# Kernel start and tail rebalanced across VectorE and GpSimd, with the attention-output matmuls reordered

A Trainium2 kernel in raw Bass, reviewed for correctness before it was run.

## The reference

~~~python
import numpy as np
import jax
import jax.numpy as jnp
def _softmax(x, axis=-1):
    return jax.nn.softmax(x, axis=axis)
def _gelu(x):
    return jax.nn.gelu(x, approximate=True)
def _silu(x):
    return jax.nn.silu(x)
def _sigmoid(x):
    return jax.nn.sigmoid(x)
def _layernorm(x, axis=-1, eps=1e-05):
    m = jnp.mean(x, axis=axis, keepdims=True)
    v = jnp.var(x, axis=axis, keepdims=True)
    return (x - m) / jnp.sqrt(v + eps)
def _scatter_add(tgt, idx, src, axis=0):
    return tgt.at[idx].add(src)
def _segment_sum(src, seg, n):
    return jax.ops.segment_sum(src, seg, n)
kernel_name = 'mk_xattn_seq_d2_seqx_r2_007d8a'
def setup_inputs(seed: int=0):
    np.random.seed(seed)
    _w = jnp.asarray
    def _rec_inputs():
        import jax
        import jax.numpy as jnp
        _rk = jax.random.key(seed)
        x = 7.22e-05 + 1 * jax.random.normal(jax.random.fold_in(_rk, 1), (16, 256, 2048), jnp.float32)
        _lenS = 256 - jax.random.randint(jax.random.fold_in(_rk, 7), (16,), 0, max(1, 256 // 4) + 1, jnp.int32)
        _lenS2 = 256 - jax.random.randint(jax.random.fold_in(_rk, 8), (16,), 0, max(1, 256 // 4) + 1, jnp.int32)
        _ctx_4096P = jax.random.normal(jax.random.fold_in(_rk, 11), (16, 16, 2048), jnp.float32)
        _ctx_4096c = jax.random.dirichlet(jax.random.fold_in(_rk, 511), 0.3 * jnp.ones((16,), jnp.float32), (16, 256))
        _ctx_4096t = jnp.einsum('bsk,bkd->bsd', _ctx_4096c, _ctx_4096P)
        _ctx_4096t = _ctx_4096t * jax.lax.rsqrt(jnp.mean(jnp.square(_ctx_4096t)) + 1e-12) * 0.953939
        ctx_4096 = 4.13588e-05 + 0.999923 * (_ctx_4096t + 0.3 * jax.random.normal(jax.random.fold_in(_rk, 611), (16, 256, 2048), jnp.float32))
        _validS = jnp.arange(256)[None, :] < _lenS[:, None]
        _validS2 = jnp.arange(256)[None, :] < _lenS2[:, None]
        _causal = jnp.tril(jnp.ones((256, 256), dtype=bool))
        mask_Bx1x4096_ff1 = jnp.where(jnp.ones((16, 1, 2048), dtype=bool), 1.0, 0.0).astype(jnp.float32)
        return (x, ctx_4096, mask_Bx1x4096_ff1)
    x, ctx_4096, mask_Bx1x4096_ff1 = _rec_inputs()
    def _L0_xattn_setup():
        import jax, jax.numpy as jnp
        import numpy as np
        NUM_HEADS = 8
        CHUNK = 64
        EPS = 1e-05
        NEG = -1000000000.0
        def _chunk_attn(q, k, v, masks, W_in, b_in, W_out, b_out):
            N, C, T = q.shape
            H, Dh = (NUM_HEADS, C // NUM_HEADS)
            nc = T // CHUNK
            Wq, Wk, Wv = jnp.split(W_in, 3, axis=0)
            bq, bk, bv = jnp.split(b_in, 3, axis=0)
            def proj(t, W, b):
                t = t.transpose(0, 2, 1) @ W.T + b
                return t.reshape(N, nc, CHUNK, H, Dh)
            qh = proj(q, Wq, bq)
            kh = proj(k, Wk, bk)
            vh = proj(v, Wv, bv)
            scale = 1.0 / jnp.sqrt(jnp.asarray(Dh, q.dtype))
            scores = jnp.einsum('bnqhd,bnkhd->bnhqk', qh, kh) * scale
            km = masks[:, 0, :].reshape(N, nc, CHUNK)
            scores = scores + jnp.where(km[:, :, None, None, :] > 0, 0.0, NEG)
            attn = jax.nn.softmax(scores, axis=-1)
            out = jnp.einsum('bnhqk,bnkhd->bnqhd', attn, vh).reshape(N, T, C)
            out = out @ W_out.T + b_out
            out = out.transpose(0, 2, 1) * masks
            return out
        key = jax.random.key(seed)
        ks = jax.random.split(key, 8)
        N, C, T = (4, 256, 2048)
        x = jax.random.normal(ks[0], (N, C, T), dtype=jnp.float32)
        q = jax.random.normal(ks[1], (N, C, T), dtype=jnp.float32)
        k = jax.random.normal(ks[2], (N, C, T), dtype=jnp.float32)
        v = jax.random.normal(ks[3], (N, C, T), dtype=jnp.float32)
        masks = jnp.ones((N, 1, T), dtype=jnp.float32)
        s = 1.0 / np.sqrt(C)
        W_in = jax.random.normal(ks[4], (3 * C, C), dtype=jnp.float32) * s
        b_in = jnp.zeros((3 * C,), dtype=jnp.float32)
        W_out = jax.random.normal(ks[5], (C, C), dtype=jnp.float32) * s
        b_out = jnp.zeros((C,), dtype=jnp.float32)
        return {'x': x, 'q': q, 'k': k, 'v': v, 'masks': masks, 'W_in': W_in, 'b_in': b_in, 'W_out': W_out, 'b_out': b_out}
    _L0_xattn_all = _L0_xattn_setup()
    _L0_xattn_in = {k: v for k, v in _L0_xattn_all.items() if k in ('W_in', 'b_in', 'W_out', 'b_out')}
    del _L0_xattn_all
    def _L1_xattn_setup():
        import jax, jax.numpy as jnp
        import numpy as np
        NUM_HEADS = 8
        CHUNK = 64
        EPS = 1e-05
        NEG = -1000000000.0
        def _chunk_attn(q, k, v, masks, W_in, b_in, W_out, b_out):
            N, C, T = q.shape
            H, Dh = (NUM_HEADS, C // NUM_HEADS)
            nc = T // CHUNK
            Wq, Wk, Wv = jnp.split(W_in, 3, axis=0)
            bq, bk, bv = jnp.split(b_in, 3, axis=0)
            def proj(t, W, b):
                t = t.transpose(0, 2, 1) @ W.T + b
                return t.reshape(N, nc, CHUNK, H, Dh)
            qh = proj(q, Wq, bq)
            kh = proj(k, Wk, bk)
            vh = proj(v, Wv, bv)
            scale = 1.0 / jnp.sqrt(jnp.asarray(Dh, q.dtype))
            scores = jnp.einsum('bnqhd,bnkhd->bnhqk', qh, kh) * scale
            km = masks[:, 0, :].reshape(N, nc, CHUNK)
            scores = scores + jnp.where(km[:, :, None, None, :] > 0, 0.0, NEG)
            attn = jax.nn.softmax(scores, axis=-1)
            out = jnp.einsum('bnhqk,bnkhd->bnqhd', attn, vh).reshape(N, T, C)
            out = out @ W_out.T + b_out
            out = out.transpose(0, 2, 1) * masks
            return out
        key = jax.random.key(seed)
        ks = jax.random.split(key, 8)
        N, C, T = (4, 256, 2048)
        x = jax.random.normal(ks[0], (N, C, T), dtype=jnp.float32)
        q = jax.random.normal(ks[1], (N, C, T), dtype=jnp.float32)
        k = jax.random.normal(ks[2], (N, C, T), dtype=jnp.float32)
        v = jax.random.normal(ks[3], (N, C, T), dtype=jnp.float32)
        masks = jnp.ones((N, 1, T), dtype=jnp.float32)
        s = 1.0 / np.sqrt(C)
        W_in = jax.random.normal(ks[4], (3 * C, C), dtype=jnp.float32) * s
        b_in = jnp.zeros((3 * C,), dtype=jnp.float32)
        W_out = jax.random.normal(ks[5], (C, C), dtype=jnp.float32) * s
        b_out = jnp.zeros((C,), dtype=jnp.float32)
        return {'x': x, 'q': q, 'k': k, 'v': v, 'masks': masks, 'W_in': W_in, 'b_in': b_in, 'W_out': W_out, 'b_out': b_out}
    _L1_xattn_all = _L1_xattn_setup()
    _L1_xattn_in = {k: v for k, v in _L1_xattn_all.items() if k in ('W_in', 'b_in', 'W_out', 'b_out')}
    del _L1_xattn_all
    return {'x': x, 'ctx_4096': ctx_4096, 'mask_Bx1x4096_ff1': mask_Bx1x4096_ff1, 'L0_xattn_W_in': _L0_xattn_in['W_in'], 'L0_xattn_b_in': _L0_xattn_in['b_in'], 'L0_xattn_W_out': _L0_xattn_in['W_out'], 'L0_xattn_b_out': _L0_xattn_in['b_out'], 'L1_xattn_W_in': _L1_xattn_in['W_in'], 'L1_xattn_b_in': _L1_xattn_in['b_in'], 'L1_xattn_W_out': _L1_xattn_in['W_out'], 'L1_xattn_b_out': _L1_xattn_in['b_out']}
def reference(x, ctx_4096, mask_Bx1x4096_ff1, L0_xattn_W_in, L0_xattn_b_in, L0_xattn_W_out, L0_xattn_b_out, L1_xattn_W_in, L1_xattn_b_in, L1_xattn_W_out, L1_xattn_b_out):
    import jax
    import jax.numpy as jnp
    def _L0_xattn_ref(x, q, k, v, masks, W_in, b_in, W_out, b_out):
        import jax, jax.numpy as jnp
        import numpy as np
        NUM_HEADS = 8
        CHUNK = 64
        EPS = 1e-05
        NEG = -1000000000.0
        def _chunk_attn(q, k, v, masks, W_in, b_in, W_out, b_out):
            N, C, T = q.shape
            H, Dh = (NUM_HEADS, C // NUM_HEADS)
            nc = T // CHUNK
            Wq, Wk, Wv = jnp.split(W_in, 3, axis=0)
            bq, bk, bv = jnp.split(b_in, 3, axis=0)
            def proj(t, W, b):
                t = t.transpose(0, 2, 1) @ W.T + b
                return t.reshape(N, nc, CHUNK, H, Dh)
            qh = proj(q, Wq, bq)
            kh = proj(k, Wk, bk)
            vh = proj(v, Wv, bv)
            scale = 1.0 / jnp.sqrt(jnp.asarray(Dh, q.dtype))
            scores = jnp.einsum('bnqhd,bnkhd->bnhqk', qh, kh) * scale
            km = masks[:, 0, :].reshape(N, nc, CHUNK)
            scores = scores + jnp.where(km[:, :, None, None, :] > 0, 0.0, NEG)
            attn = jax.nn.softmax(scores, axis=-1)
            out = jnp.einsum('bnhqk,bnkhd->bnqhd', attn, vh).reshape(N, T, C)
            out = out @ W_out.T + b_out
            out = out.transpose(0, 2, 1) * masks
            return out
        out = _chunk_attn(q, k, v, masks, W_in, b_in, W_out, b_out) + x
        mu = jnp.mean(out, axis=2, keepdims=True)
        var = jnp.mean(jnp.square(out - mu), axis=2, keepdims=True)
        return (out - mu) * jax.lax.rsqrt(var + EPS)
    def _L1_xattn_ref(x, q, k, v, masks, W_in, b_in, W_out, b_out):
        import jax, jax.numpy as jnp
        import numpy as np
        NUM_HEADS = 8
        CHUNK = 64
        EPS = 1e-05
        NEG = -1000000000.0
        def _chunk_attn(q, k, v, masks, W_in, b_in, W_out, b_out):
            N, C, T = q.shape
            H, Dh = (NUM_HEADS, C // NUM_HEADS)
            nc = T // CHUNK
            Wq, Wk, Wv = jnp.split(W_in, 3, axis=0)
            bq, bk, bv = jnp.split(b_in, 3, axis=0)
            def proj(t, W, b):
                t = t.transpose(0, 2, 1) @ W.T + b
                return t.reshape(N, nc, CHUNK, H, Dh)
            qh = proj(q, Wq, bq)
            kh = proj(k, Wk, bk)
            vh = proj(v, Wv, bv)
            scale = 1.0 / jnp.sqrt(jnp.asarray(Dh, q.dtype))
            scores = jnp.einsum('bnqhd,bnkhd->bnhqk', qh, kh) * scale
            km = masks[:, 0, :].reshape(N, nc, CHUNK)
            scores = scores + jnp.where(km[:, :, None, None, :] > 0, 0.0, NEG)
            attn = jax.nn.softmax(scores, axis=-1)
            out = jnp.einsum('bnhqk,bnkhd->bnqhd', attn, vh).reshape(N, T, C)
            out = out @ W_out.T + b_out
            out = out.transpose(0, 2, 1) * masks
            return out
        out = _chunk_attn(q, k, v, masks, W_in, b_in, W_out, b_out) + x
        mu = jnp.mean(out, axis=2, keepdims=True)
        var = jnp.mean(jnp.square(out - mu), axis=2, keepdims=True)
        return (out - mu) * jax.lax.rsqrt(var + EPS)
    x = _L0_xattn_ref(x, ctx_4096, ctx_4096, ctx_4096, mask_Bx1x4096_ff1, L0_xattn_W_in, L0_xattn_b_in, L0_xattn_W_out, L0_xattn_b_out)
    x = _L1_xattn_ref(x, ctx_4096, ctx_4096, ctx_4096, mask_Bx1x4096_ff1, L1_xattn_W_in, L1_xattn_b_in, L1_xattn_W_out, L1_xattn_b_out)
    return x
_drawn_inputs = setup_inputs
def setup_inputs(seed=0):
    import zlib
    import numpy as np
    out = dict(_drawn_inputs(seed))
    spreads = {'L0_xattn_b_in': (0.0, 0.552),
     'L0_xattn_b_out': (0.0, 0.8),
     'L1_xattn_b_in': (0.0, 0.509),
     'L1_xattn_b_out': (0.0, 0.8)}
    factors = {}
    for name, (base, spread) in spreads.items():
        noise = np.random.default_rng([zlib.crc32(name.encode()), seed]).standard_normal(out[name].shape)
        drawn = base * np.exp(spread * noise) if base else spread * noise
        out[name] = jnp.asarray(drawn.astype(out[name].dtype))
    for name, factor in factors.items():
        out[name] = (out[name] * factor).astype(out[name].dtype)
    return out
~~~

## The kernel before

This version passed the check below.

~~~python
import concourse.bass as bass
from concourse import mybir
from contextlib import ExitStack
BATCH, CH, TIME = 16, 256, 2048
HEADS, CHUNK = 8, 64
HEAD_DIM = CH // HEADS
LAYERS = 2
P = 128
KT = CH // P
BLK = 512
PAIRS = BLK // (2 * CHUNK)
CHUNKS = BLK // CHUNK
BLOCKS_PER_BATCH = TIME // BLK
BLOCKS = BATCH * BLOCKS_PER_BATCH
UNITS = BLOCKS * LAYERS
STEPS = UNITS * PAIRS
HEADS_PER_TILE = P // HEAD_DIM
SCALE = float(HEAD_DIM) ** -0.5
NEG = -1.0e9
EPS = 1.0e-5
SOFT = 4
RES_RING = 8
ATT_RING = 4
def build_attention(nc, x, ctx_in, mask, w_in_t, b_in, w_out_t, b_out, out):
    f32, f32r = mybir.dt.float32, mybir.dt.float32r
    ALU, ACT, AX = mybir.AluOpType, mybir.ActivationFunctionType, mybir.AxisListType
    ctx_blocks = ctx_in.rearrange("n (k p) (b t) -> n b p k t", p=P, t=BLK)
    x_blocks = x.rearrange("n (k p) (b t) -> n b p k t", p=P, t=BLK)
    out_blocks = out.rearrange("n (k p) (b t) -> n b p k t", p=P, t=BLK)
    mask_rows = mask.rearrange("n o (b t) -> n b (o t)", t=BLK)
    mask_keys = mask.rearrange("n o (b p c k) -> n b c (o p) k", p=PAIRS, c=2, k=CHUNK)
    with ExitStack() as es:
        def sb(name, shape, dt=f32):
            return es.enter_context(nc.sbuf_tensor(name, shape, dt))
        def pb(name):
            return es.enter_context(nc.psum_tensor(name, [P, 512], f32))
        def sem(name):
            return es.enter_context(nc.semaphore(name))
        w_in_hi = [sb(f"w_in_hi{l}", [P, KT, 3 * CH], f32r) for l in range(LAYERS)]
        w_in_lo = [sb(f"w_in_lo{l}", [P, KT, 3 * CH], f32r) for l in range(LAYERS)]
        w_out_hi = [sb(f"w_out_hi{l}", [P, KT, CH], f32r) for l in range(LAYERS)]
        w_out_lo = [sb(f"w_out_lo{l}", [P, KT, CH], f32r) for l in range(LAYERS)]
        bias_in = sb("bias_in", [P, LAYERS, 3 * KT])
        bias_q = sb("bias_q", [P, LAYERS, KT])
        bias_out = sb("bias_out", [P, LAYERS, KT])
        ident = sb("ident", [P, P])
        ctx_raw = sb("ctx_raw", [P, KT, BLK])
        ctx_hi = sb("ctx_hi", [P, KT, BLK], f32r)
        ctx_lo = sb("ctx_lo", [P, KT, BLK], f32r)
        x_raw = sb("x_raw", [P, KT, BLK])
        q_sb = [sb(f"q{l}", [P, KT, BLK]) for l in range(LAYERS)]
        k_sb = [sb(f"k{l}", [P, KT, CHUNKS, HEADS_PER_TILE, CHUNK]) for l in range(LAYERS)]
        v_sb = [sb(f"v{l}", [P, PAIRS, 2, CH // 2]) for l in range(LAYERS)]
        soft = [sb(f"soft{j}", [P, HEADS, CHUNK]) for j in range(SOFT)]
        softT = [sb(f"softT{j}", [P, HEADS // 2, P]) for j in range(2)]
        top = sb("top", [P, SOFT, HEADS])
        total = sb("total", [P, SOFT, HEADS])
        inv_total = sb("inv_total", [P, SOFT, HEADS])
        o_hi = sb("o_hi", [P, KT, BLK], f32r)
        o_lo = sb("o_lo", [P, KT, BLK], f32r)
        mask0 = sb("mask0", [P, BLK])
        mask1 = sb("mask1", [P, BLK])
        mask_bc = [mask0, mask1]
        key_mask = sb("key_mask", [P, PAIRS, CHUNK])
        key_neg = sb("key_neg", [P, PAIRS, CHUNK])
        masked_out = sb("masked_out", [P, KT, BLK])
        res = sb("res", [P, RES_RING, KT, BLK])
        att1 = sb("att1", [P, ATT_RING, KT, BLK])
        stats = [sb(f"stats{l}", [P, KT, BLOCKS_PER_BATCH, 6]) for l in range(LAYERS)]
        mean_var = [sb(f"mean_var{l}", [P, KT, 2]) for l in range(LAYERS)]
        var_eps = sb("var_eps", [P, LAYERS, KT])
        rstd = sb("rstd", [P, LAYERS, KT])
        minus_half = sb("minus_half", [P, LAYERS, KT])
        scores = [pb("scores0"), pb("scores1")]
        proj = [pb("proj0"), pb("proj1")]
        probsT = [pb("probsT0"), pb("probsT1")]
        att = [pb("att0"), pb("att1_ps")]
        stage = res[:, :, :, :].rearrange("p a k t -> p (a k t)")
        PER_LAYER = KT * 3 * CH + KT * CH
        w_in_raw = [stage[:, l * PER_LAYER:l * PER_LAYER + KT * 3 * CH].rearrange("p (k n) -> p k n", k=KT)
                    for l in range(LAYERS)]
        w_out_raw = [stage[:, l * PER_LAYER + KT * 3 * CH:(l + 1) * PER_LAYER].rearrange("p (k n) -> p k n", k=KT)
                     for l in range(LAYERS)]
        w_loaded, bias_loaded = [sem(f"w_loaded{k}") for k in range(4)], sem("bias_loaded")
        ctx_loaded, x_loaded, keymask_loaded = sem("ctx_loaded"), sem("x_loaded"), sem("keymask_loaded")
        mask_loaded = [sem("mask0_loaded"), sem("mask1_loaded")]
        out_stored = sem("out_stored")
        keys_zeroed, ident_ready, consts_ready = sem("keys_zeroed"), sem("ident_ready"), sem("consts_ready")
        w_hi_ready, w_lo_ready, bias_q_ready = sem("w_hi_ready"), sem("w_lo_ready"), sem("bias_q_ready")
        q_filled, k_filled, v_filled, w_filled = sem("q_filled"), sem("k_filled"), sem("v_filled"), sem("w_filled")
        scores_filled, probsT_filled, att_filled = sem("scores_filled"), sem("probsT_filled"), sem("att_filled")
        q_stored, k_stored, v_stored, o_hi_stored = sem("q_stored"), sem("k_stored"), sem("v_stored"), sem("o_hi_stored")
        ctx_hi_ready, exp_done, softT_stored = sem("ctx_hi_ready"), sem("exp_done"), sem("softT_stored")
        masked, topped, shifted = sem("masked"), sem("topped"), sem("shifted")
        totalled, inverted = sem("totalled"), sem("inverted")
        o_lo_stored, w_taken, key_neg_ready = sem("o_lo_stored"), sem("w_taken"), sem("key_neg_ready")
        stats_done, aggregated, var_ready = sem("stats_done"), sem("aggregated"), sem("var_ready")
        norm0_done, norm1_done = sem("norm0_done"), sem("norm1_done")
        divided, x_added, res1_added = sem("divided"), sem("x_added"), sem("res1_added")
        ctx_lo_ready, rstd_ready = sem("ctx_lo_ready"), sem("rstd_ready")
        pe_waited, dve_waited = sem("pe_waited"), sem("dve_waited")
        block = es.enter_context(nc.Block())
        def exists(index, count):
            return not isinstance(index, int) or 0 <= index < count
        def reached(eng, semaphore, count):
            if not (isinstance(count, int) and count <= 0):
                eng.wait_ge(semaphore, count)
        @block.sync
        def _(sp):
            def at(blocks, i):
                return blocks[i // BLOCKS_PER_BATCH, i % BLOCKS_PER_BATCH]
            def load_ctx(i):
                sp.dma_start(ctx_raw[:], at(ctx_blocks, i)).then_inc(ctx_loaded, 16)
            def load_key_mask(i):
                for c in range(2):
                    sp.dma_start(key_mask[c * CHUNK:(c + 1) * CHUNK], at(mask_keys, i)[c].partition_broadcast(CHUNK))\
                      .then_inc(keymask_loaded, 16)
            def load_mask(l, i):
                sp.dma_start(mask_bc[l][:], at(mask_rows, i).partition_broadcast(P)).then_inc(mask_loaded[l], 16)
            def store_out(i):
                sp.wait_ge(norm1_done, i + 1)
                sp.dma_start(at(out_blocks, i), res[:, i % RES_RING]).then_inc(out_stored, 16)
            def sp_block(r, norm1=False):
                reached(sp, x_added, r)
                sp.dma_start(x_raw[:], at(x_blocks, r)).then_inc(x_loaded, 16)
                if exists(r + 2, BLOCKS):
                    sp.wait_ge(key_neg_ready, r + 2)
                    load_key_mask(r + 2)
                sp.wait_ge(w_taken, 4 * r + 2)
                load_mask(1, r)
                if exists(r + 1, BLOCKS):
                    load_mask(0, r + 1)
                if norm1:
                    store_out(r - RES_RING)
                if exists(r + 3, BLOCKS):
                    sp.wait_ge(ctx_lo_ready, r + 3)
                    load_ctx(r + 3)
            load_ctx(0)
            for l in range(LAYERS):
                sp.dma_start(w_in_raw[l], w_in_t[l].rearrange("(k p) n -> p k n", p=P)).then_inc(w_loaded[l], 16)
            for l in range(LAYERS):
                sp.dma_start(bias_in[:, l], b_in[l]).then_inc(bias_loaded, 16)
                sp.dma_start(bias_out[:, l], b_out[l]).then_inc(bias_loaded, 16)
            load_key_mask(0)
            for l in range(LAYERS):
                sp.dma_start(w_out_raw[l], w_out_t[l].rearrange("(k p) n -> p k n", p=P)).then_inc(w_loaded[2 + l], 16)
            load_mask(0, 0)
            sp.wait_ge(key_neg_ready, 1)
            load_key_mask(1)
            for i in range(2):
                sp.wait_ge(ctx_lo_ready, i + 1)
                load_ctx(i + 1)
            sp_block(0)
            with sp.Fori(1, RES_RING) as r:
                sp_block(r)
            with sp.Fori(RES_RING, BLOCKS - 3) as r:
                sp_block(r, norm1=True)
            for r in range(BLOCKS - 3, BLOCKS):
                sp_block(r, norm1=True)
            with sp.Fori(BLOCKS - RES_RING, BLOCKS) as i:
                store_out(i)
            sp.wait_ge(out_stored, 16 * BLOCKS)
        @block.tensor
        def _(pe):
            def passes(dst, products, filled=None):
                for j, (w, m) in enumerate(products):
                    mm = nc.tensor.matmul(dst, w, m, start=(j == 0), stop=(j == len(products) - 1))
                if filled is not None:
                    mm.then_inc(filled, 1)
            def project(l, what, m, bank, filled):
                cols = slice((what * KT + m) * P, (what * KT + m + 1) * P)
                passes(proj[bank][:, :],
                       [(w[:, k, cols], c[:, k, :]) for w, c in
                        ((w_in_lo[l], ctx_hi), (w_in_hi[l], ctx_lo), (w_in_hi[l], ctx_hi)) for k in range(KT)],
                       filled)
            def project_values(l, half):
                for j in range(2):
                    tok = slice((2 * half + j) * P, (2 * half + j + 1) * P)
                    passes(proj[half][:, j * CH:(j + 1) * CH],
                           [(c[:, k, tok], w[:, k, 2 * CH:3 * CH]) for w, c in
                            ((w_in_lo[l], ctx_hi), (w_in_hi[l], ctx_lo), (w_in_hi[l], ctx_hi)) for k in range(KT)],
                           v_filled if j == 1 else None)
            def fill_in(u, l, p, bank):
                if p == 1:
                    if exists(u - 3, UNITS):
                        pe.wait_ge(w_taken, 2 * u - 5 + bank)
                    else:
                        reached(pe, v_stored, 2 * u - 1 + bank)
                else:
                    pe.wait_ge((k_stored, q_stored)[bank], 2 * u + p - 1)
                if p < 3:
                    project(l, 1 - bank, p - 1, bank, (k_filled, q_filled)[bank])
                else:
                    project_values(l, bank)
            def fill_out(u, l, m):
                if exists(u + 2, UNITS):
                    pe.wait_ge(v_stored, 2 * u + 5 + m)
                elif exists(u + 1, UNITS):
                    pe.wait_ge(v_stored, 2 * u + 3 + m)
                else:
                    pe.wait_ge(w_taken, 2 * u - 1 + m)
                pe.wait_ge(o_lo_stored, 2 * u + 2)
                passes(proj[m][:, :],
                       [(w[:, k, m * P:(m + 1) * P], o[:, k, :]) for w, o in
                        ((w_out_lo[l], o_hi), (w_out_hi[l], o_lo), (w_out_hi[l], o_hi)) for k in range(KT)],
                       w_filled)
            def transposes(s, j):
                pe.wait_ge(divided, s + 1)
                reached(pe, softT_stored, s - 1)
                flat = soft[j % SOFT][:, :, :].rearrange("p h k -> p (h k)")
                for hp in range(HEADS // 2):
                    t = nc.tensor.transpose(probsT[j % 2][:, hp * P:(hp + 1) * P], flat[:, hp * P:(hp + 1) * P], ident[:])
                t.then_inc(probsT_filled, 1)
            def score(s, u, l, p):
                if p == 0:
                    pe.wait_ge(q_stored, 2 * u + 2)
                    pe.wait_ge(k_stored, 2 * u + 2)
                reached(pe, masked, s - 1)
                w = HEADS_PER_TILE * CHUNK
                for g in range(KT):
                    for c in range(2):
                        tok = slice((2 * p + c) * CHUNK, (2 * p + c + 1) * CHUNK)
                        mm = nc.tensor.matmul(scores[p % 2][c * CHUNK:(c + 1) * CHUNK, g * w:(g + 1) * w],
                                              q_sb[l][:, g, tok],
                                              k_sb[l][:, g, 2 * p + c].rearrange("p h k -> p (h k)"),
                                              start=True, stop=True)
                mm.then_inc(scores_filled, 1)
            def attend(s, u, l, p, j):
                if p == 0:
                    pe.wait_ge(v_stored, 2 * u + 2)
                    reached(pe, o_lo_stored, 2 * u)
                pe.wait_ge(softT_stored, s + 1)
                pe.sem_inc(pe_waited)
                for h in range(HEADS):
                    for c in range(2):
                        rows = slice(CHUNK * (h % 2), CHUNK * (h % 2) + CHUNK)
                        q4 = h % HEADS_PER_TILE
                        mm = nc.tensor.matmul(
                            att[h // HEADS_PER_TILE][q4 * HEAD_DIM:(q4 + 1) * HEAD_DIM,
                                                     p * P + c * CHUNK:p * P + (c + 1) * CHUNK],
                            v_sb[l][rows, p, c, (h // 2) * HEAD_DIM:(h // 2 + 1) * HEAD_DIM],
                            softT[j % 2][rows, h // 2, c * CHUNK:(c + 1) * CHUNK],
                            start=True, stop=True)
                mm.then_inc(att_filled, 1)
            def pe_block(i, steps=range(2 * PAIRS)):
                for j in steps:
                    l, p = j // PAIRS, j % PAIRS
                    s, u = 8 * i + j, 2 * i + l
                    if exists(s - 3, STEPS):
                        transposes(s - 3, j + 5)
                    if exists(s, STEPS):
                        score(s, u, l, p)
                    if j == 5 and exists(i + 1, BLOCKS):
                        pe.wait_ge(ctx_lo_ready, i + 2)
                    for bank in range(2):
                        if p == 0 and exists(u - 2, UNITS):
                            fill_out(u - 2, l, bank)
                        elif p > 0 and exists(u + 1, UNITS):
                            fill_in(u + 1, 1 - l, p, bank)
                    if exists(s - 3, STEPS):
                        if p == 3:
                            attend(s - 3, u, l, 0, j + 5)
                        else:
                            attend(s - 3, u - 1, 1 - l, p + 1, j + 5)
            pe.wait_ge(w_lo_ready, 1)
            pe.wait_ge(ctx_lo_ready, 1)
            for p in range(1, PAIRS):
                for bank in range(2):
                    fill_in(0, 0, p, bank)
            pe.wait_ge(w_lo_ready, 4)
            pe.wait_ge(ident_ready, 2)
            pe_block(0)
            with pe.Fori(1, BLOCKS - 1) as i:
                pe_block(i)
            pe_block(BLOCKS - 1)
            pe_block(BLOCKS, range(3))
            for m in range(KT):
                fill_out(UNITS - 1, 1, m)
        @block.scalar
        def _(act):
            def split_ctx_hi(i):
                act.wait_ge(ctx_loaded, 16 * (i + 1))
                reached(act, v_filled, 4 * i)
                nc.scalar.activation(ctx_hi[:], ctx_raw[:], ACT.Copy).then_inc(ctx_hi_ready, 1)
            def store_q(u, l, m):
                act.wait_ge(q_filled, 2 * u + m + 1)
                reached(act, scores_filled, 4 * u - 4)
                nc.scalar.activation(q_sb[l][:, m, :], proj[1][:, :], ACT.Identity, bias=bias_q[:, l, m:m + 1],
                                     scale=SCALE).then_inc(q_stored, 1)
            def store_k(u, l, m):
                act.wait_ge(k_filled, 2 * u + m + 1)
                reached(act, scores_filled, 4 * u - 4)
                for h in range(HEADS_PER_TILE):
                    rows = slice(h * HEAD_DIM, (h + 1) * HEAD_DIM)
                    c = nc.scalar.activation(k_sb[l][rows, m, :, h, :],
                                             proj[0][rows, :].rearrange("p (c k) -> p c k", k=CHUNK),
                                             ACT.Identity, bias=bias_in[rows, l, KT + m:KT + m + 1])
                c.then_inc(k_stored, 1)
            def store_v(u, l, half):
                act.wait_ge(v_filled, 2 * u + half + 1)
                reached(act, att_filled, 4 * u - 4)
                for c in range(2):
                    src = proj[half][c * CHUNK:(c + 1) * CHUNK, :]\
                        .rearrange("p (j h par d) -> p par j h d", j=2, par=2, d=HEAD_DIM)
                    for par in range(2):
                        dst = v_sb[l][par * CHUNK:(par + 1) * CHUNK, 2 * half:2 * half + 2, c, :]\
                            .rearrange("p j (h d) -> p j h d", d=HEAD_DIM)
                        v = nc.scalar.activation(dst, src[:, par], ACT.Copy)
                v.then_inc(v_stored, 1)
            def store_in(u, l, p):
                if p < 3:
                    store_k(u, l, p - 1)
                    store_q(u, l, p - 1)
                else:
                    for half in range(2):
                        store_v(u, l, half)
            def store_softT(s, j):
                act.wait_ge(probsT_filled, s + 1)
                reached(act, att_filled, s - 1)
                nc.scalar.activation(softT[j % 2][:, :, :].rearrange("p h q -> p (h q)"), probsT[j % 2][:, :],
                                     ACT.Copy).then_inc(softT_stored, 1)
            def exponentials(s, j):
                act.wait_ge(shifted, s + 1)
                nc.scalar.activation(soft[j % SOFT][:], soft[j % SOFT][:], ACT.Exp).then_inc(exp_done, 1)
            def store_o_hi(u, l):
                act.wait_ge(att_filled, 4 * u + 4)
                reached(act, w_filled, 2 * u)
                for g in range(KT):
                    nc.scalar.activation(o_hi[:, g, :], att[g][:, :], ACT.Identity,
                                         bias=bias_in[:, l, 2 * KT + g:2 * KT + g + 1]).then_inc(o_hi_stored, 1)
            def act_block(i, steps=range(2 * PAIRS)):
                for j in steps:
                    l, p = j // PAIRS, j % PAIRS
                    s, u = 8 * i + j, 2 * i + l
                    if p == 3 and exists(u - 1, UNITS):
                        store_o_hi(u - 1, 1 - l)
                    if exists(s - 3, STEPS):
                        store_softT(s - 3, j + 5)
                    if exists(s - 1, STEPS):
                        exponentials(s - 1, j + 7)
                    if j == 4 and exists(i + 1, BLOCKS):
                        split_ctx_hi(i + 1)
                    if p > 0 and exists(u + 1, UNITS):
                        store_in(u + 1, 1 - l, p)
            split_ctx_hi(0)
            for l in range(LAYERS):
                act.wait_ge(w_loaded[l], 16)
                nc.scalar.activation(w_in_hi[l][:], w_in_raw[l], ACT.Copy).then_inc(w_hi_ready, 1)
            for l in range(LAYERS):
                act.wait_ge(w_loaded[2 + l], 16)
                nc.scalar.activation(w_out_hi[l][:], w_out_raw[l], ACT.Copy).then_inc(w_hi_ready, 1)
            act.wait_ge(bias_loaded, 64)
            act.wait_ge(bias_q_ready, 1)
            act.wait_ge(keys_zeroed, 2)
            for p in range(1, PAIRS):
                store_in(0, 0, p)
            act_block(0)
            with act.Fori(1, BLOCKS - 1) as i:
                act_block(i)
            act_block(BLOCKS - 1)
            act_block(BLOCKS, range(4))
        @block.vector
        def _(dve):
            def make_key_neg(i):
                dve.wait_ge(keymask_loaded, 32 * (i + 1))
                nc.vector.tensor_scalar(key_neg[:], key_mask[:], 0.0, NEG, ALU.is_le, ALU.mult)\
                  .then_inc(key_neg_ready, 1)
            def store_o_lo(u, l):
                for g in range(KT):
                    dve.wait_ge(o_hi_stored, 2 * u + g + 1)
                    nc.vector.scalar_tensor_tensor(out=o_lo[:, g, :], in0=att[g][:, :],
                                                   scalar=bias_in[:, l, 2 * KT + g:2 * KT + g + 1],
                                                   in1=o_hi[:, g, :].bitcast(f32), op0=ALU.add,
                                                   op1=ALU.subtract).then_inc(o_lo_stored, 1)
            def sums(s, j):
                dve.wait_ge(exp_done, s + 1)
                nc.vector.reduce_sum(total[:, j % SOFT, :], soft[j % SOFT][:], AX.X).then_inc(totalled, 1)
            def invert(s, j):
                dve.wait_ge(totalled, s + 1)
                reached(dve, divided, s - 3)
                nc.vector.reciprocal(inv_total[:, j % SOFT, :], total[:, j % SOFT, :]).then_inc(inverted, 1)
            def mask_scores(s, j, p):
                dve.wait_ge(scores_filled, s + 1)
                reached(dve, probsT_filled, s - 3)
                nc.vector.tensor_tensor(soft[j % SOFT][:], scores[p % 2][:, :].rearrange("p (h k) -> p h k", k=CHUNK),
                                        key_neg[:, p, :].unsqueeze(1).to_broadcast([P, HEADS, CHUNK]),
                                        ALU.add).then_inc(masked, 1)
            def maxima(s, j):
                dve.wait_ge(masked, s + 1)
                nc.vector.reduce_max(top[:, j % SOFT, :], soft[j % SOFT][:], AX.X).then_inc(topped, 1)
            def shift(s, j):
                dve.wait_ge(topped, s + 1)
                nc.vector.tensor_tensor(soft[j % SOFT][:], soft[j % SOFT][:],
                                        top[:, j % SOFT, :].unsqueeze(2).to_broadcast([P, HEADS, CHUNK]),
                                        ALU.subtract).then_inc(shifted, 1)
            def take_out(l, r):
                dve.wait_ge(mask_loaded[l], 16 * (r + 1))
                for m in range(KT):
                    dve.wait_ge(w_filled, 4 * r + 2 * l + m + 1)
                    dst = masked_out[:, m, :] if l == 0 else att1[:, r % ATT_RING, m, :]
                    nc.vector.scalar_tensor_tensor(out=dst, in0=proj[m][:, :], scalar=bias_out[:, l, m:m + 1],
                                                   in1=mask_bc[l][:], op0=ALU.add, op1=ALU.mult)\
                      .then_inc(w_taken, 1)
            def normalise(l, i, n, done):
                dve.wait_ge(rstd_ready, n)
                for m in range(KT):
                    r = nc.vector.tensor_scalar(res[:, i % RES_RING, m, :], res[:, i % RES_RING, m, :],
                                                mean_var[l][:, m, 0:1], rstd[:, l, m:m + 1],
                                                ALU.subtract, ALU.mult)
                r.then_inc(done, 1)
            def statistics(l, i, b):
                for m in range(KT):
                    nc.vector.bn_stats(stats[l][:, m, b, :], res[:, i % RES_RING, m, :]).then_inc(stats_done, 1)
            def aggregate(n, layers, stats_so_far):
                dve.wait_ge(stats_done, stats_so_far)
                dve.sem_inc(dve_waited)
                for l in layers:
                    for m in range(KT):
                        a = nc.vector.bn_aggr(mean_var[l][:, m, :], stats[l][:, m, :, :].rearrange("p b s -> p (b s)"))
                a.then_inc(aggregated, 1)
                dve.wait_ge(aggregated, n + 1)
                for l in layers:
                    v = nc.vector.tensor_scalar(var_eps[:, l, :], mean_var[l][:, :, 1], EPS, None, ALU.add)
                v.then_inc(var_ready, 1)
            def dve_block(i, n=None, b=None, steps=range(2 * PAIRS), norm0=False, norm1=False):
                r = i - 1
                for j in steps:
                    l, p = j // PAIRS, j % PAIRS
                    s, u = 8 * i + j, 2 * i + l
                    if exists(s - 2, STEPS):
                        sums(s - 2, j + 6)
                    if exists(s, STEPS):
                        mask_scores(s, j, p)
                    if exists(s - 2, STEPS):
                        invert(s - 2, j + 6)
                    if p == 3 and exists(u - 1, UNITS):
                        store_o_lo(u - 1, 1 - l)
                    if exists(s, STEPS):
                        maxima(s, j)
                    if j == 1 and norm0:
                        normalise(0, r - ATT_RING, n, norm0_done)
                    if j == 5 and b is not None:
                        dve.wait_ge(x_added, r + 1)
                        statistics(0, r, b)
                    if j == 6 and norm0:
                        dve.wait_ge(res1_added, r - ATT_RING + 1)
                        statistics(1, r - ATT_RING, b)
                    if exists(s, STEPS):
                        shift(s, j)
                    if j == 0 and b is not None:
                        take_out(0, r)
                        if norm1:
                            normalise(1, r - RES_RING, n, norm1_done)
                    if j == 4 and b is not None:
                        if norm0:
                            dve.wait_ge(res1_added, r - ATT_RING + 1)
                        take_out(1, r)
                    if j == 7 and exists(i + 1, BLOCKS):
                        make_key_neg(i + 1)
                        dve.wait_ge(key_neg_ready, i + 2)
            for k, (lo, hi, raw) in enumerate([(w_in_lo[l], w_in_hi[l], w_in_raw[l]) for l in range(LAYERS)] +
                                              [(w_out_lo[l], w_out_hi[l], w_out_raw[l]) for l in range(LAYERS)]):
                dve.wait_ge(w_hi_ready, k + 1)
                nc.vector.tensor_tensor(lo[:], raw, hi[:].bitcast(f32), ALU.subtract).then_inc(w_lo_ready, 1)
            dve.wait_ge(bias_loaded, 64)
            nc.vector.tensor_scalar(bias_q[:], bias_in[:, :, 0:KT], SCALE, None, ALU.mult).then_inc(bias_q_ready, 1)
            make_key_neg(0)
            dve.wait_ge(key_neg_ready, 1)
            NB = BLOCKS_PER_BATCH
            dve_block(0)
            with dve.Fori(0, NB) as b:
                dve_block(b + 1, 0, b)
            aggregate(0, [0], 2 * NB)
            with dve.Fori(0, NB) as b:
                dve_block(b + NB + 1, 1, b, norm0=True)
            aggregate(1, [0, 1], 6 * NB)
            with dve.Fori(2, BATCH - 1) as n:
                with dve.Fori(0, NB) as b:
                    dve_block(dve.snap(n * NB + b + 1), n, b, norm0=True, norm1=True)
                aggregate(n, [0, 1], (4 * n + 2) * NB)
            n = BATCH - 1
            with dve.Fori(0, NB - 2) as b:
                dve_block(b + n * NB + 1, n, b, norm0=True, norm1=True)
            dve_block(BLOCKS - 1, n, NB - 2, norm0=True, norm1=True)
            dve_block(BLOCKS, n, NB - 1, norm0=True, norm1=True)
            aggregate(n, [0, 1], (4 * n + 2) * NB)
            for b in range(NB):
                normalise(0, BLOCKS - NB + b, BATCH, norm0_done)
            for b in range(NB):
                normalise(1, BLOCKS - 2 * NB + b, BATCH, norm1_done)
            for b in range(NB):
                dve.wait_ge(res1_added, BLOCKS - NB + b + 1)
                statistics(1, BLOCKS - NB + b, b)
            aggregate(BATCH, [1], 4 * BLOCKS)
            for b in range(NB):
                normalise(1, BLOCKS - NB + b, BATCH + 1, norm1_done)
        @block.gpsimd
        def _(pool):
            def split_ctx_lo(i):
                pool.wait_ge(ctx_hi_ready, i + 1)
                nc.gpsimd.tensor_tensor(ctx_lo[:], ctx_raw[:], ctx_hi[:].bitcast(f32), ALU.subtract)\
                  .then_inc(ctx_lo_ready, 1)
            def divide(s, j):
                pool.wait_ge(inverted, s + 1)
                nc.gpsimd.tensor_tensor(soft[j % SOFT][:], soft[j % SOFT][:],
                                        inv_total[:, j % SOFT, :].unsqueeze(2).to_broadcast([P, HEADS, CHUNK]),
                                        ALU.mult).then_inc(divided, 1)
            def add_x(r, recycled):
                pool.wait_ge(w_taken, 4 * r + 2)
                pool.wait_ge(x_loaded, 16 * (r + 1))
                if recycled:
                    pool.wait_ge(out_stored, 16 * (r - RES_RING + 1))
                nc.gpsimd.tensor_tensor(res[:, r % RES_RING], masked_out[:], x_raw[:], ALU.add).then_inc(x_added, 1)
            def add_residual(i):
                pool.wait_ge(norm0_done, i + 1)
                pool.wait_ge(w_taken, 4 * i + 4)
                nc.gpsimd.tensor_tensor(res[:, i % RES_RING], res[:, i % RES_RING], att1[:, i % ATT_RING], ALU.add)\
                  .then_inc(res1_added, 1)
            def inverse_std(n, lo, hi):
                pool.wait_ge(var_ready, n + 1)
                nc.gpsimd.tensor_tensor(rstd[:, lo:hi, :], var_eps[:, lo:hi, :], minus_half[:, lo:hi, :], ALU.pow)\
                  .then_inc(rstd_ready, 1)
            def pool_block(i, residuals=True, norm0=False, norm1=False):
                for j in range(2 * PAIRS):
                    s = 8 * i + j
                    if exists(s - 2, STEPS):
                        divide(s - 2, j + 6)
                    if j == 2 and norm0:
                        add_residual(i - 1 - ATT_RING)
                    if j == 3 and residuals:
                        add_x(i - 1, recycled=norm1)
                    if j == 4 and exists(i + 1, BLOCKS):
                        split_ctx_lo(i + 1)
            split_ctx_lo(0)
            for l in range(LAYERS):
                nc.gpsimd.memset(k_sb[l][:], 0.0).then_inc(keys_zeroed, 1)
            nc.gpsimd.memset(minus_half[:], -0.5).then_inc(consts_ready, 1)
            nc.gpsimd.memset(ident[:], 0.0).then_inc(ident_ready, 1)
            pool.wait_ge(ident_ready, 1)
            nc.gpsimd.affine_select(out=ident[:], in_=ident[:], compare_op=ALU.not_equal, fill=1.0,
                                    base=0, pattern=[[-1, P]], channel_multiplier=1).then_inc(ident_ready, 1)
            pool.wait_ge(consts_ready, 1)
            NB = BLOCKS_PER_BATCH
            pool_block(0, residuals=False)
            with pool.Fori(0, NB) as b:
                pool_block(b + 1)
            inverse_std(0, 0, 1)
            with pool.Fori(0, NB) as b:
                pool_block(b + NB + 1, norm0=True)
            inverse_std(1, 0, 2)
            with pool.Fori(2, BATCH - 1) as n:
                with pool.Fori(0, NB) as b:
                    pool_block(pool.snap(n * NB + b + 1), norm0=True, norm1=True)
                inverse_std(n, 0, 2)
            n = BATCH - 1
            with pool.Fori(n * NB + 1, BLOCKS - 1) as i:
                pool_block(i, norm0=True, norm1=True)
            pool_block(BLOCKS - 1, norm0=True, norm1=True)
            pool_block(BLOCKS, norm0=True, norm1=True)
            inverse_std(n, 0, 2)
            with pool.Fori(BLOCKS - NB, BLOCKS) as i:
                add_residual(i)
            inverse_std(BATCH, 1, 2)
def kernel(**inputs):
    import numpy as np
    import concourse.bacc as bacc
    from concourse.bass_utils import run_bass_kernel_spmd
    nc = bacc.Bacc("TRN2", target_bir_lowering=False, num_devices=1)
    arrays = {}
    def dram_in(name, a):
        arrays[name] = np.ascontiguousarray(a)
        return nc.dram_tensor(name, a.shape, mybir.dt.from_np(a.dtype), kind="ExternalInput").ap()
    x = dram_in("x_dram", np.asarray(inputs["x"]))
    ctx_in = dram_in("ctx_dram", np.asarray(inputs["ctx_4096"]))
    mask = dram_in("mask_dram", np.asarray(inputs["mask_Bx1x4096_ff1"]))
    w_in_t, b_in, w_out_t, b_out = [], [], [], []
    for l in range(LAYERS):
        w_in_t.append(dram_in(f"w_in_t{l}_dram", np.asarray(inputs[f"L{l}_xattn_W_in"]).T))
        b_in.append(dram_in(f"b_in{l}_dram", np.asarray(inputs[f"L{l}_xattn_b_in"]).reshape(-1, P).T))
        w_out_t.append(dram_in(f"w_out_t{l}_dram", np.asarray(inputs[f"L{l}_xattn_W_out"]).T))
        b_out.append(dram_in(f"b_out{l}_dram", np.asarray(inputs[f"L{l}_xattn_b_out"]).reshape(-1, P).T))
    out = nc.dram_tensor("out_dram", (BATCH, CH, TIME), mybir.dt.float32, kind="ExternalOutput").ap()
    build_attention(nc, x, ctx_in, mask, w_in_t, b_in, w_out_t, b_out, out)
    r = run_bass_kernel_spmd(nc, [arrays], core_ids=[0])
    return r.results[0]["out_dram"]
~~~

## The change

The change shortens the two ends of the kernel and tightens the attention-output matmuls. Zeroing of the two key buffers is split between VectorE and GpSimd so that the two memsets run side by side, each with its own semaphore. The `attend` loop now walks the heads inside each chunk, so consecutive small matmuls alternate row and column tiles of the array. In the last block the layer-0 statistics and normalisation run before the final output projection is taken, and VectorE itself adds the last residual instead of handing it to GpSimd.

~~~diff
--- before.py
+++ after.py
@@ -84,9 +84,10 @@
         w_loaded, bias_loaded = [sem(f"w_loaded{k}") for k in range(4)], sem("bias_loaded")
         ctx_loaded, x_loaded, keymask_loaded = sem("ctx_loaded"), sem("x_loaded"), sem("keymask_loaded")
         mask_loaded = [sem("mask0_loaded"), sem("mask1_loaded")]
         out_stored = sem("out_stored")
-        keys_zeroed, ident_ready, consts_ready = sem("keys_zeroed"), sem("ident_ready"), sem("consts_ready")
+        keys0_zeroed, keys1_zeroed = sem("keys0_zeroed"), sem("keys1_zeroed")
+        ident_ready, consts_ready = sem("ident_ready"), sem("consts_ready")
         w_hi_ready, w_lo_ready, bias_q_ready = sem("w_hi_ready"), sem("w_lo_ready"), sem("bias_q_ready")
         q_filled, k_filled, v_filled, w_filled = sem("q_filled"), sem("k_filled"), sem("v_filled"), sem("w_filled")
         scores_filled, probsT_filled, att_filled = sem("scores_filled"), sem("probsT_filled"), sem("att_filled")
         q_stored, k_stored, v_stored, o_hi_stored = sem("q_stored"), sem("k_stored"), sem("v_stored"), sem("o_hi_stored")
@@ -94,9 +95,9 @@
         masked, topped, shifted = sem("masked"), sem("topped"), sem("shifted")
         totalled, inverted = sem("totalled"), sem("inverted")
         o_lo_stored, w_taken, key_neg_ready = sem("o_lo_stored"), sem("w_taken"), sem("key_neg_ready")
         stats_done, aggregated, var_ready = sem("stats_done"), sem("aggregated"), sem("var_ready")
-        norm0_done, norm1_done = sem("norm0_done"), sem("norm1_done")
+        norm0_done, norm1_done, last_res1_added = sem("norm0_done"), sem("norm1_done"), sem("last_res1_added")
         divided, x_added, res1_added = sem("divided"), sem("x_added"), sem("res1_added")
         ctx_lo_ready, rstd_ready = sem("ctx_lo_ready"), sem("rstd_ready")
         pe_waited, dve_waited = sem("pe_waited"), sem("dve_waited")
         block = es.enter_context(nc.Block())
@@ -230,10 +231,10 @@
                     pe.wait_ge(v_stored, 2 * u + 2)
                     reached(pe, o_lo_stored, 2 * u)
                 pe.wait_ge(softT_stored, s + 1)
                 pe.sem_inc(pe_waited)
-                for h in range(HEADS):
-                    for c in range(2):
+                for c in range(2):
+                    for h in range(HEADS):
                         rows = slice(CHUNK * (h % 2), CHUNK * (h % 2) + CHUNK)
                         q4 = h % HEADS_PER_TILE
                         mm = nc.tensor.matmul(
                             att[h // HEADS_PER_TILE][q4 * HEAD_DIM:(q4 + 1) * HEAD_DIM,
@@ -350,9 +351,10 @@
                 act.wait_ge(w_loaded[2 + l], 16)
                 nc.scalar.activation(w_out_hi[l][:], w_out_raw[l], ACT.Copy).then_inc(w_hi_ready, 1)
             act.wait_ge(bias_loaded, 64)
             act.wait_ge(bias_q_ready, 1)
-            act.wait_ge(keys_zeroed, 2)
+            act.wait_ge(keys0_zeroed, 1)
+            act.wait_ge(keys1_zeroed, 1)
             for p in range(1, PAIRS):
                 store_in(0, 0, p)
             act_block(0)
             with act.Fori(1, BLOCKS - 1) as i:
@@ -457,8 +459,9 @@
                         take_out(1, r)
                     if j == 7 and exists(i + 1, BLOCKS):
                         make_key_neg(i + 1)
                         dve.wait_ge(key_neg_ready, i + 2)
+            nc.vector.memset(k_sb[0][:], 0.0).then_inc(keys0_zeroed, 1)
             for k, (lo, hi, raw) in enumerate([(w_in_lo[l], w_in_hi[l], w_in_raw[l]) for l in range(LAYERS)] +
                                               [(w_out_lo[l], w_out_hi[l], w_out_raw[l]) for l in range(LAYERS)]):
                 dve.wait_ge(w_hi_ready, k + 1)
                 nc.vector.tensor_tensor(lo[:], raw, hi[:].bitcast(f32), ALU.subtract).then_inc(w_lo_ready, 1)
@@ -481,17 +484,28 @@
             n = BATCH - 1
             with dve.Fori(0, NB - 2) as b:
                 dve_block(b + n * NB + 1, n, b, norm0=True, norm1=True)
             dve_block(BLOCKS - 1, n, NB - 2, norm0=True, norm1=True)
-            dve_block(BLOCKS, n, NB - 1, norm0=True, norm1=True)
+            dve_block(BLOCKS, n, NB - 1, steps=range(4), norm0=True, norm1=True)
+            dve.wait_ge(x_added, BLOCKS)
+            statistics(0, BLOCKS - 1, NB - 1)
+            dve.wait_ge(res1_added, BLOCKS - ATT_RING)
+            statistics(1, BLOCKS - 1 - ATT_RING, NB - 1)
             aggregate(n, [0, 1], (4 * n + 2) * NB)
             for b in range(NB):
                 normalise(0, BLOCKS - NB + b, BATCH, norm0_done)
+            take_out(1, BLOCKS - 1)
+            dve.wait_ge(norm0_done, BLOCKS)
+            dve.wait_ge(w_taken, 2 * UNITS)
+            nc.vector.tensor_tensor(res[:, (BLOCKS - 1) % RES_RING], res[:, (BLOCKS - 1) % RES_RING],
+                                    att1[:, (BLOCKS - 1) % ATT_RING], ALU.add).then_inc(last_res1_added, 1)
             for b in range(NB):
                 normalise(1, BLOCKS - 2 * NB + b, BATCH, norm1_done)
-            for b in range(NB):
+            for b in range(NB - 1):
                 dve.wait_ge(res1_added, BLOCKS - NB + b + 1)
                 statistics(1, BLOCKS - NB + b, b)
+            dve.wait_ge(last_res1_added, 1)
+            statistics(1, BLOCKS - 1, NB - 1)
             aggregate(BATCH, [1], 4 * BLOCKS)
             for b in range(NB):
                 normalise(1, BLOCKS - NB + b, BATCH + 1, norm1_done)
         @block.gpsimd
@@ -531,10 +545,9 @@
                         add_x(i - 1, recycled=norm1)
                     if j == 4 and exists(i + 1, BLOCKS):
                         split_ctx_lo(i + 1)
             split_ctx_lo(0)
-            for l in range(LAYERS):
-                nc.gpsimd.memset(k_sb[l][:], 0.0).then_inc(keys_zeroed, 1)
+            nc.gpsimd.memset(k_sb[1][:], 0.0).then_inc(keys1_zeroed, 1)
             nc.gpsimd.memset(minus_half[:], -0.5).then_inc(consts_ready, 1)
             nc.gpsimd.memset(ident[:], 0.0).then_inc(ident_ready, 1)
             pool.wait_ge(ident_ready, 1)
             nc.gpsimd.affine_select(out=ident[:], in_=ident[:], compare_op=ALU.not_equal, fill=1.0,
@@ -557,9 +570,9 @@
                 pool_block(i, norm0=True, norm1=True)
             pool_block(BLOCKS - 1, norm0=True, norm1=True)
             pool_block(BLOCKS, norm0=True, norm1=True)
             inverse_std(n, 0, 2)
-            with pool.Fori(BLOCKS - NB, BLOCKS) as i:
+            with pool.Fori(BLOCKS - NB, BLOCKS - 1) as i:
                 add_residual(i)
             inverse_std(BATCH, 1, 2)
 def kernel(**inputs):
     import numpy as np
~~~

## The check

The check is the build for the chip, then a run in the instruction-level simulator with its race detector on. The run must end, and the outputs must be finite and agree with the reference within bounds. The ways it can end:

A. it passes
B. a data race: two accesses to the same memory (SBUF, PSUM or DRAM) that nothing orders, a PSUM bank conflict among them
C. a semaphore race: a wait that different increments can meet, or an increment or clear that is not ordered with a wait and can change what the wait sees
D. deadlock or hang: instructions wait on each other for ever, whether the build finds the cycle, the simulator stops, or the run times out
E. NaN or inf turns up in an output or on the way
F. wrong values: finite, but they differ from the reference by more than the check allows
G. a read of memory that was never written or still holds another tile's data, or an access out of bounds
H. the build refuses the kernel: no space, an operand or instruction that the hardware rules do not allow, or a check of the builder such as low-precision accumulation
I. the chip stops the program with an error

## The review, before the run

Constants: BLOCKS=64, UNITS=128, STEPS=512, NB=4, RES_RING=8, ATT_RING=4.

**Tail, deadlock.** This area was reordered most.
- `dve_block(BLOCKS, ..., steps=range(4))` still runs the last sums and inversions, `take_out(0, 63)`, `normalise(1, 55)`, `normalise(0, 59)` and `store_o_lo(127)`. The dropped steps 4 to 7 held only `take_out(1, 63)` and two `statistics` calls, and all three reappear below.
- `dve.wait_ge(x_added, BLOCKS)` needs `add_x(63)`, which waits for `w_taken` 254. That is 63·4 plus the two from `take_out(0, 63)`.
- `add_x(63)` also needs `out_stored` 16·56, so `store_out(55)`, so `norm1_done` 56, given at step 0. `add_residual(59)` ahead of it needs `norm0_done` 60, given at step 1.
- The last `fill_out(127, 1, m)` waits for `w_taken` 253+m, at most 254, and `o_lo_stored` 256. Both are met before VectorE reaches its new waits, so delaying `take_out(1, 63)` blocks nobody.
- No other engine waits for `w_taken` above 254. GpSimd's `add_residual(63)`, which did, is gone, and SP stops at 4·63+2.

**Tail, counts.**
- `stats_done`: layer 0 gives 128 and layer 1 through block 59 gives 120, total 248 = (4·15+2)·4. Four more calls give 256 = `4 * BLOCKS`.
- `res1_added`: 60 from the pool blocks plus three from `Fori(BLOCKS - NB, BLOCKS - 1)` makes 63. VectorE's loop over `range(NB - 1)` asks for 61, 62 and 63.
- `rstd_ready` reaches 16 and 17 as asked. `norm1_done` ends at 64 for SP's last stores.
- `norm0_done` 64 and `w_taken` 256 are exact totals raised by VectorE's own earlier instructions.

**Tail, data.**
- `take_out(1, 63)` writes `att1` slot 3, last read by `add_residual(59)`. The preceding `dve.wait_ge(res1_added, BLOCKS - ATT_RING)` asks for 60 and covers it.
- The new add touches `res` slot 7 and `att1` slot 3. GpSimd is then on `res` slots 4 to 6 and `att1` slots 0 to 2, so they are disjoint.
- Same-engine read-after-write is guarded at each link: `norm0_done` for the normalised rows, `w_taken` for `att1`, and `last_res1_added` before `statistics(1, BLOCKS - 1, NB - 1)`. `norm0_done` sits on the second of two writes, the pattern `aggregated` already uses.
- The earlier DMA read of `res` slot 7 by `store_out(55)` is ordered through `out_stored`, `add_x` and `x_added`.
- `proj` is read after `w_filled` 255 and 256, with no later PE write to those banks. `mask_bc[1]` is guarded by `mask_loaded[1]`.
- `rstd[:, 1]` is rewritten only after `var_ready` 17, which VectorE raises after the `normalise(1, 56..59)` reads.

**Attention-output order.** Each matmul is its own `start=True, stop=True` group on a disjoint output.
- Head h always uses row half h%2, quadrant h%4 and bank h//4. No bank and quadrant therefore receives two row tiles, the collision case in the Trainium skill's PSUM page.
- The old order also placed different row tiles back to back in one bank, at each h boundary except from h=3 to h=4.
- A later `start` clears written bits but leaves the earlier chunk's data, and nothing accumulates.
- The last matmul is still h=7, c=1, so `att_filled` marks the same point. The wait and `pe.sem_inc(pe_waited)` still precede the group.

**Start.** VectorE zeroes `k_sb[0]` and GpSimd zeroes `k_sb[1]`. ACT waits for `keys0_zeroed` and `keys1_zeroed` before any `store_k`, and PE follows through `k_stored`. The VectorE memset waits on nothing, so it closes no cycle. It uses the same contiguous fp32 operand as before, and no reference to `keys_zeroed` remains.

**Build and numerics.** There are 53 semaphores, no new buffers, and fp32 add operands of shape [128, 2, 512] starting at partition 0. The arithmetic is unchanged.

**Least trust:** the VectorE tail from `take_out(1, BLOCKS - 1)` to the added `tensor_tensor`, because ownership of the last residual moves between engines there. Its waits close.

Chances: A 93%, B 2.5%, C 1%, D 1.5%, E 0.3%, F 0.7%, G 0.3%, H 0.5%, I 0.2%.

Forecast: A

## The result

The version passed the check.

## Which parts matter

Each of these was run through the same check:

- the change without its part at lines 461 to 485 (from `for k, (lo, hi, raw) in enumerate([(w_in_lo[l], w_in_hi[l], w_in_raw[l`) of the kernel before: deadlocked ("DeadlockException: Deadlock detected! / simulate(): machine quiescent with 59 timeline(s) still parked — deadlock: /   core 0 I-1569: parked on SemWait { wait: SyncWait { sync_type: semaphore, id: 111, ant_name: Some("keys0_zeroed"), wait_mode: sem_ge_imm, wait_value: Some(1), wait_reg: None }, receive_overhead_ns: 4 }")

## Why

The run passed, so with the race detector on no unordered access was reported and the outputs agreed with the reference. The code shows why at each place the change moved.

**Key zeroing.** ACT is the waiter. In its prologue, before any `store_in`, it runs `act.wait_ge(keys0_zeroed, 1)` and `act.wait_ge(keys1_zeroed, 1)`. The first semaphore is raised by the first instruction in VectorE's stream, `nc.vector.memset(k_sb[0][:], 0.0).then_inc(keys0_zeroed, 1)`. That memset waits for nothing, so no cycle can form through that semaphore.

The left-out run confirms the need for it. Without the part at lines 461 to 485 the machine stopped with an instruction parked on `keys0_zeroed`, value 1, and the code has only one wait on that semaphore, ACT's. The GpSimd memset raises `keys1_zeroed` only, so nothing was left to raise the other. This was a missing increment, not two engines waiting on each other. PE then stalls behind it: `fill_in` at p=2 waits for `k_stored`, which ACT raises later in its order.

That run stopped at the start of the kernel. It says nothing about the tail lines that were left out with the memset.

**Moving `take_out(1, 63)` later.** PE's last `fill_out(127, 1, m)` needs `w_taken` 253 and 254. `take_out(0, 63)` brings the count to 254 at j=0, and `steps=range(4)` keeps that step. It also keeps `store_o_lo(127)` at j=3, which gives the `o_lo_stored` 256 that PE needs. Ending the steps before j=3 would have lost that call, so PE could never fill the last projection and VectorE would hang on `w_filled` (not run).

**The statistics moved out of the block.** They keep their guards: `dve.wait_ge(x_added, BLOCKS)` for `res` slot 7 and `dve.wait_ge(res1_added, BLOCKS - ATT_RING)` for slot 3. Layer 0 has then raised `stats_done` 128 times and layer 1 has raised it 120 times. The sum, 248, is what `aggregate(n, [0, 1], (4 * n + 2) * NB)` asks for with n=15.

**Ownership of the last residual.** GpSimd's loop now ends at `BLOCKS - 1`, so `res1_added` ends at 63. VectorE's loop over `range(NB - 1)` asks for 61 to 63, and block 63 uses `last_res1_added`. Keeping the old loop bound on VectorE would wait for 64 and hang. Keeping it on GpSimd would add the residual twice into `res` slot 7 with nothing ordering the two adds. Neither was run.

**The new VectorE add.** It reads rows and `att1` data that VectorE has just written. The Trainium skill's page "VectorE: DVE Perf Modes" says the drain between operations does not make such a read safe. The waits for `norm0_done` 64 and `w_taken` 256 do. Both values are totals that VectorE has already issued, so the waits end. GpSimd meanwhile touches only `res` slots 4 to 6 and `att1` slots 0 to 2.

**The `attend` order.** Every matmul has its own `start=True, stop=True` and its own output, so order cannot change a sum. The last one is h=7, c=1 in both orders, so `att_filled` still follows all sixteen.

The evidence does not settle which of the tail waits are individually needed, and it shows no time saved. The reordered loop and the moved residual were not left out on their own in any run shown.

## On a chip

The page "PSUM — Partial Sum Buffer" of the Trainium skill quotes a vendor guide saying that different row tiles cannot access one PSUM bank at the same time, while its measured errors are for one bank and one quadrant. The new `attend` order alternates row halves at every head, within one bank except from head 3 to head 4 and from head 7 to head 0, always in different quadrants, so a chip run would have to confirm that this is clean. This rests on that page and on the `rows` and `q4` slices in the code.

## The review in hindsight

The forecast was right. The deciding step was counting the tail with real numbers. "The last `fill_out(127, 1, m)` waits for `w_taken` 253+m, at most 254" showed, together with "No other engine waits for `w_taken` above 254", that delaying `take_out(1, 63)` could block no engine. The sums 248 and 256 for `stats_done`, and 63 for `res1_added`, closed the waits on those two semaphores.

The review also said of the VectorE memset that it "waits on nothing, so it closes no cycle", and that ACT waits for both semaphores before any `store_k`. The left-out run fits that: without the memset an instruction stays parked on `keys0_zeroed`.

One real gap: on the PE order the review closed the collision question by bank and quadrant. The PSUM page also carries the vendor's wider sentence about row tiles sharing a bank, and the review did not weigh it. It did note that the old order had such neighbours too. This does not affect the simulator's verdict.

## What to carry to other kernels

When work moves from one engine to another, recount every semaphore the old owner raised: each waiter's largest value must still be reached, and whatever reads the moved piece's result must be ordered after the new owner's write, here by its signals on `keys0_zeroed` and `last_res1_added`. When a semaphore is split in two, check that every half has an instruction that raises it; one missing increment here parked the machine. When an engine takes over a step that reads its own fresh results, give it a wait on those results, because program order alone does not protect the read.
